# A change to a kernel

A Trainium2 kernel in Tile for eight cores. Each change is traced through the code before it is run; then its result is given, and at the end why.

## The reference

~~~python
import numpy as np
import jax
import jax.numpy as jnp
def _softmax(x, axis=-1):
    return jax.nn.softmax(x, axis=axis)
def _gelu(x):
    return jax.nn.gelu(x, approximate=True)
def _silu(x):
    return jax.nn.silu(x)
def _sigmoid(x):
    return jax.nn.sigmoid(x)
def _layernorm(x, axis=-1, eps=1e-5):
    m = jnp.mean(x, axis=axis, keepdims=True)
    v = jnp.var(x, axis=axis, keepdims=True)
    return (x - m) / jnp.sqrt(v + eps)
def _scatter_add(tgt, idx, src, axis=0):
    return tgt.at[idx].add(src)
def _segment_sum(src, seg, n):
    return jax.ops.segment_sum(src, seg, n)
kernel_name = 'mk_conv_preact_d1_conv_nhwc256_78d74f'
def setup_float32(seed: int = 0):
    np.random.seed(seed)
    _w = jnp.asarray
    def _rec_inputs():
        import jax
        import jax.numpy as jnp
        _gk = jax.random.key(0)
        x = -0.0003929 + 0.9999 * jax.random.normal(jax.random.fold_in(_gk, 1), (1, 256, 256, 256), jnp.float32)
        return x
    x = _rec_inputs()
    def _L0_conv_setup():
        import jax, jax.numpy as jnp
        import numpy as np
        EPS = 1e-05
        def _to_heads(x, B, s, i, h, d):
            return jnp.transpose(x.reshape(B, s, i, h, d), (0, 2, 3, 1, 4))
        key = jax.random.key(0)
        ks = jax.random.split(key, 8)
        B, s, i, c = (1, 256, 256, 256)
        h, d = (8, 32)
        m = jax.random.normal(ks[0], (B, s, i, c), dtype=jnp.float32)
        msa_mask = jnp.ones((B, s, i), dtype=jnp.float32)
        sc = 1.0 / np.sqrt(c)
        return {'m': m, 'msa_mask': msa_mask, 'ln_w': jnp.ones((c,), jnp.float32), 'ln_b': jnp.zeros((c,), jnp.float32), 'wq': jax.random.normal(ks[1], (h * d, c), jnp.float32) * sc, 'wk': jax.random.normal(ks[2], (h * d, c), jnp.float32) * sc, 'wv': jax.random.normal(ks[3], (h * d, c), jnp.float32) * sc, 'wg': jax.random.normal(ks[4], (h * d, c), jnp.float32) * sc, 'bg': jnp.zeros((h * d,), jnp.float32), 'wo': jax.random.normal(ks[5], (c, h * d), jnp.float32) * sc, 'bo': jnp.zeros((c,), jnp.float32)}
    _L0_conv_all = _L0_conv_setup()
    _L0_conv_in = {k: v for k, v in _L0_conv_all.items() if k in ('msa_mask', 'ln_w', 'ln_b', 'wq', 'wk', 'wv', 'wg', 'bg', 'wo', 'bo', )}
    del _L0_conv_all
    return {
        "x": x,
        "L0_conv_msa_mask": _L0_conv_in["msa_mask"],
        "L0_conv_ln_w": _L0_conv_in["ln_w"],
        "L0_conv_ln_b": _L0_conv_in["ln_b"],
        "L0_conv_wq": _L0_conv_in["wq"],
        "L0_conv_wk": _L0_conv_in["wk"],
        "L0_conv_wv": _L0_conv_in["wv"],
        "L0_conv_wg": _L0_conv_in["wg"],
        "L0_conv_bg": _L0_conv_in["bg"],
        "L0_conv_wo": _L0_conv_in["wo"],
        "L0_conv_bo": _L0_conv_in["bo"],
    }
def reference_float32(x, L0_conv_msa_mask, L0_conv_ln_w, L0_conv_ln_b, L0_conv_wq, L0_conv_wk, L0_conv_wv, L0_conv_wg, L0_conv_bg, L0_conv_wo, L0_conv_bo):
    import jax
    import jax.numpy as jnp
    def _L0_conv_ref(m, msa_mask, ln_w, ln_b, wq, wk, wv, wg, bg, wo, bo):
        import jax, jax.numpy as jnp
        import numpy as np
        EPS = 1e-05
        def _to_heads(x, B, s, i, h, d):
            return jnp.transpose(x.reshape(B, s, i, h, d), (0, 2, 3, 1, 4))
        B, s, i, c = m.shape
        hd = wq.shape[0]
        d = 32
        h = hd // d
        mu = jnp.mean(m, axis=-1, keepdims=True)
        var = jnp.mean(jnp.square(m - mu), axis=-1, keepdims=True)
        m_norm = (m - mu) * jax.lax.rsqrt(var + EPS) * ln_w + ln_b
        q = _to_heads(m_norm @ wq.T, B, s, i, h, d)
        k = _to_heads(m_norm @ wk.T, B, s, i, h, d)
        v = _to_heads(m_norm @ wv.T, B, s, i, h, d)
        gate = jax.nn.sigmoid(_to_heads(m_norm @ wg.T + bg, B, s, i, h, d))
        mk = jnp.transpose(msa_mask, (0, 2, 1)) > 0
        mv = mk.astype(q.dtype)[:, :, None, :, None]
        q = q * mv
        k = k * mv
        v = v * mv
        gate = gate * mv
        logits = jnp.einsum('bihqd,bihkd->bihqk', q, k) / jnp.sqrt(jnp.asarray(d, q.dtype))
        pair_mask = (mk[:, :, None, :] & mk[:, :, :, None])[:, :, None, :, :]
        logits = jnp.where(pair_mask, logits, jnp.asarray(-1000000000.0, q.dtype))
        attn = jax.nn.softmax(logits, axis=-1)
        o = jnp.einsum('bihqk,bihkd->bihqd', attn, v)
        o = o * gate * mv
        o = jnp.transpose(o, (0, 1, 3, 2, 4)).reshape(B, i, s, h * d)
        o = o @ wo.T + bo
        return jnp.transpose(o, (0, 2, 1, 3))
    def _gn(v, G=32, eps=1e-5):
        B_, H_, W_, C_ = v.shape
        g = v.reshape(B_, H_, W_, G, C_ // G)
        m = jnp.mean(g, axis=(1, 2, 4), keepdims=True)
        s = jnp.var(g, axis=(1, 2, 4), keepdims=True)
        return ((g - m) / jnp.sqrt(s + eps)).reshape(v.shape)
    def _ln_c(v, eps=1e-6):
        m = jnp.mean(v, axis=-1, keepdims=True)
        s = jnp.var(v, axis=-1, keepdims=True)
        return (v - m) / jnp.sqrt(s + eps)
    def _ln_t(v, eps=1e-5):
        m = jnp.mean(v, axis=-1, keepdims=True)
        s = jnp.var(v, axis=-1, keepdims=True)
        return (v - m) / jnp.sqrt(s + eps)
    def _to_tokens(v):
        B_, H_, W_, C_ = v.shape
        return v.reshape(B_, H_ * W_, C_)
    def _from_tokens(t, like):
        return t.reshape(like.shape)
    x = x + _L0_conv_ref(_gn(x), L0_conv_msa_mask, L0_conv_ln_w, L0_conv_ln_b, L0_conv_wq, L0_conv_wk, L0_conv_wv, L0_conv_wg, L0_conv_bg, L0_conv_wo, L0_conv_bo)
    return x
_drawn_inputs = setup_float32
def setup_float32(seed=0):
    import zlib
    import numpy as np
    out = dict(_drawn_inputs(seed))
    spreads = {'L0_conv_ln_w': (1.0, 0.2),
     'L0_conv_ln_b': (0.0, 0.1),
     'L0_conv_bg': (0.0, 2.0),
     'L0_conv_bo': (0.0, 0.1)}
    factors = {}
    for name, (base, spread) in spreads.items():
        noise = np.random.default_rng([zlib.crc32(name.encode()), seed]).standard_normal(out[name].shape)
        drawn = base * np.exp(spread * noise) if base else spread * noise
        out[name] = jnp.asarray(drawn.astype(out[name].dtype))
    for name, factor in factors.items():
        out[name] = (out[name] * factor).astype(out[name].dtype)
    return out
def setup_inputs():
    return {k: jnp.asarray(v).astype(jnp.bfloat16) for k, v in setup_float32(0).items()}
def reference(**inputs):
    out = reference_float32(**{k: v.astype(jnp.float32) for k, v in inputs.items()})
    return jax.tree.map(lambda v: v.astype(jnp.bfloat16), out)
~~~

## The kernel

This version passes the check below.

~~~python
from contextlib import ExitStack
from concourse import bass, mybir
from concourse.libnrt import (
    PhysicalAddress,
    get_dma_mask_from_physical,
    logical_to_physical_core_id,
)
from concourse.masks import make_block_diagonal, make_identity
BF = mybir.dt.bfloat16
F32 = mybir.dt.float32
ACT = mybir.ActivationFunctionType
ALU = mybir.AluOpType
AX = mybir.AxisListType
ENG = mybir.EngineType
POOL = ENG.Pool
GROUPS = [list(range(8))]
NCOL = 32
CC = 2
NCH = NCOL // CC
def input_shard_spec():
    return {
        "x": (None, None, ("core_a", "core_b", "hbm"), None),
        "L0_conv_msa_mask": (None, None, ("core_a", "core_b", "hbm")),
    }
def _phys(arm, rank):
    base = arm.logical - arm.logical % 8
    return logical_to_physical_core_id(base + rank, arm.node_id_4)
EXP_SHIFT = 48.0
LIM_A = (105.0 * 32.0 ** 0.5 / 256.0) ** 8
LIM_B = (15.0 / 16.0) ** 2 * 32.0
def kernel(tc, ins, outs):
    nc = tc.nc
    V, S, G, T = nc.vector, nc.scalar, nc.gpsimd, nc.tensor
    x = ins["x"][0]
    out = outs[0][0]
    pid = nc.sync.partition_id()
    with (
        tc.sbuf_pool(name="const", bufs=1) as cp,
        tc.sbuf_pool(name="big", bufs=1) as big,
        tc.sbuf_pool(name="work", bufs=2) as wk,
        tc.sbuf_pool(name="pt", bufs=3) as ptp,
        tc.psum_pool(name="po", bufs=1) as po,
        tc.psum_pool(name="pj", bufs=2) as pj,
        ExitStack() as stack,
    ):
        xs = big.tile([128, 2, NCOL, 256], BF, name="xs")
        xT = big.tile([128, 2, NCOL * 256], BF, name="xT")
        x2T = big.tile([128, 2, NCOL * 256], BF, name="x2T")
        Rbc = big.tile([128, 48 * 128], BF, name="Rbc")
        rdram = tc.dram_tile([48, 128], BF, name="rdram")
        xv = x.rearrange("(h p) i c -> p h i c", p=128)
        def ldx(lo, hi):
            nc.sync.dma_start(out=xs[:, :, lo:hi, :], in_=xv[:, :, lo:hi, :])
        ident_f = cp.tile([128, 128], F32, name="ident_f")
        gmat = cp.tile([128, 128], F32, name="gmat")
        ident = cp.tile([128, 128], BF, name="ident")
        ones_f = cp.tile([128, 128], F32, name="ones_f")
        ones_b = cp.tile([128, 1], BF, name="ones_b")
        V.memset(ones_b[:], 1.0)
        V.memset(ones_f[:], 1.0)
        make_identity(nc, ident_f[:])
        V.tensor_copy(ident[:], ident_f[:])
        make_block_diagonal(nc, gmat[:], 8)
        m32 = cp.tile([128, 128], F32, name="m32")
        make_block_diagonal(nc, m32[:], 32)
        m32b = cp.tile([128, 128], BF, name="m32b")
        nc.gpsimd.tensor_copy(m32b[:], m32[:])
        ordered = {ENG.PE, ENG.Activation, ENG.DVE}
        pooled = stack.enter_context(ExitStack())
        pooled.enter_context(tc.manual_schedule(engines={POOL}))
        manual = stack.enter_context(ExitStack())
        manual.enter_context(tc.manual_schedule(engines=ordered))
        clim = cp.tile([128, 4], F32, name="clim")
        actw = cp.tile([128, 1], F32, name="actw")
        S.activation(actw[:], ones_f[:, 0:1], ACT.Exp)
        for k, lim in enumerate((LIM_A, LIM_B)):
            V.memset(clim[:, 2 * k : 2 * k + 2], 1.0 / lim)
        nhalf = cp.tile([128, 64], F32, name="nhalf")
        V.memset(nhalf[:], -0.5)
        names = ["wq", "wk", "wg", "wv", "wo"]
        wn = {}
        vecs = {}
        for n in names:
            wn[n] = cp.tile([128, 2, 256], BF, name="wn_" + n)
        for n in ["ln_w", "ln_b", "bo"]:
            vecs[n] = cp.tile([128, 256], BF, name="vec_" + n)
        def ldvec(n):
            nc.sync.dma_start(
                out=vecs[n][:],
                in_=ins["L0_conv_" + n][:].rearrange("(o c) -> o c", o=1).to_broadcast([128, 256]),
            )
        def ldw(n):
            nc.sync.dma_start(out=wn[n][:], in_=ins["L0_conv_" + n].rearrange("(a p) c -> p a c", p=128))
        bg = cp.tile([128, 2], BF, name="bg")
        mraw = cp.tile([128, 2, NCOL], BF, name="mraw")
        ldx(0, 4)
        ldx(4, 8)
        ldvec("ln_w")
        ldw("wq")
        ldw("wk")
        ldx(8, 16)
        ldw("wg")
        ldw("wv")
        ldvec("bo")
        ldx(16, 24)
        ldx(24, 32)
        ldvec("ln_b")
        ldw("wo")
        with nc.allow_non_contiguous_dma(reason="tiny bias"):
            nc.sync.dma_start(out=bg[:], in_=ins["L0_conv_bg"][:].rearrange("(a p) -> p a", p=128))
        nc.sync.dma_start(out=mraw[:], in_=ins["L0_conv_msa_mask"][0].rearrange("(h p) i -> p h i", p=128))
        mk = cp.tile([128, 2, NCOL], F32, name="mk")
        weff = cp.tile([128, 2, 4, 256], BF, name="weff")
        woT = cp.tile([128, 2, 256], BF, name="woT")
        wcT = cp.tile([128, 2, 4, 256], F32, name="wcT")
        bias_q = cp.tile([128, 2], F32, name="bias_q")
        bias_g = cp.tile([128, 2], F32, name="bias_g")
        bias_v = cp.tile([128, 2], F32, name="bias_v")
        bv_row = cp.tile([128, 256], F32, name="bv_row")
        part = cp.tile([128, 4], F32, name="part")
        gath = cp.tile([128, 8, 4], F32, name="gath")
        Rb = cp.tile([128, 64], BF, name="Rb")
        lin = cp.tile([128, 2, 2], BF, name="lin")
        qd = cp.tile([128, 2], BF, name="qd")
        cb = cp.tile([128, 2], F32, name="cb")
        negm = cp.tile([128, 2], F32, name="negm")
        wcb = cp.tile([128, 2, 2, 256], BF, name="wcb")
        crow = cp.tile([128, 4], F32, name="crow")
        gam = cp.tile([128, 2], F32, name="gam")
        colfix = cp.tile([128, NCOL], F32, name="colfix")
        sall = cp.tile([128, NCOL, 16], F32, name="sall")
        gms = cp.tile([128, 4, 128], BF, name="gms")
        n1s = cp.tile([128, 4, 128], BF, name="n1s")
        n2s = cp.tile([128, 4, 128], F32, name="n2s")
        bqb = cp.tile([128, 2], BF, name="bqb")
        def cert_gram(bank):
            gm = bank().rearrange("p (m t) -> p m t", m=4)
            for wi in range(2):
                for a in range(2):
                    for c in range(2):
                        w = wcb[:, c, wi, a * 128 : a * 128 + 128]
                        T.matmul(gm[:, 2 * wi + a, :], lhsT=w, rhs=w, start=(c == 0), stop=(c == 1))
            return gm
        def cert_mask(gm):
            V.tensor_tensor(gms[:], gm, m32[:].unsqueeze(1).to_broadcast([128, 4, 128]), ALU.mult)
        def cert_n1(bank):
            n1 = bank().rearrange("p (m t) -> p m t", m=4)
            for a in range(2):
                T.matmul(n1[:, a, :], lhsT=gms[:, a, :], rhs=gms[:, 2 + a, :], start=True, stop=True)
                T.matmul(n1[:, 2 + a, :], lhsT=gms[:, 2 + a, :], rhs=gms[:, a, :], start=True, stop=True)
            S.activation(n1s[:], n1, ACT.Copy)
        def cert_n2(bank):
            n2 = bank().rearrange("p (m t) -> p m t", m=4)
            for a in range(2):
                T.matmul(n2[:, a, :], lhsT=n1s[:, 2 + a, :], rhs=n1s[:, a, :], start=True, stop=True)
                T.matmul(n2[:, 2 + a, :], lhsT=n1s[:, a, :], rhs=n1s[:, 2 + a, :], start=True, stop=True)
            S.activation(n2s[:], n2, ACT.Copy)
        def cert_tr():
            for a in range(2):
                junk = wk.tile([128, 256], BF, name="junk")
                V.scalar_tensor_tensor(
                    junk[:, 0:128], n2s[:, a, :], 1.0, n2s[:, 2 + a, :], ALU.mult, ALU.mult,
                    accum_out=crow[:, a : a + 1],
                )
        def cert_y(bank):
            y = bank()
            for a in range(2):
                T.matmul(y[:, a : a + 1], lhsT=gms[:, 2 + a, :], rhs=bqb[:, a : a + 1], start=True, stop=True)
            S.activation(crow[:, 2:4], y[:, 0:2], ACT.Copy)
            G.tensor_tensor(crow[:, 2:4], crow[:, 2:4], bias_q[:], ALU.mult)
        def cert_fin():
            tb = pj.tile([128, 4], F32, name="tbc", tag="pj")
            T.matmul(tb[:, 0:4], lhsT=m32[:], rhs=crow[:], start=True, stop=True)
            S.activation(crow[:], tb[:, 0:4], ACT.Copy)
            G.tensor_tensor(crow[:], crow[:], clim[:], ALU.mult)
            G.tensor_scalar(crow[:], crow[:], 1.0, 1.0, ALU.is_le, ALU.mult)
            G.tensor_tensor(gam[:], crow[:, 0:2], crow[:, 2:4], ALU.mult)
        def ln_mm(t0, n, into=None):
            if into is None:
                into = pj.tile([128, 32 * n], F32, name="st", tag="pj")[:]
            st = into.rearrange("p (n r w) -> p n r w", r=16, w=2)
            for j in range(n):
                sl = slice((t0 + j) * 128, (t0 + j) * 128 + 128)
                for c in range(2):
                    T.matmul(
                        st[:, j], lhsT=xT[:, c, sl], rhs=lin[:, c, :].unsqueeze(1).to_broadcast([128, 16, 2]),
                        start=(c == 0), stop=False, skip_group_check=True,
                    )
                for c in range(2):
                    T.matmul(
                        st[:, j, :, 1], lhsT=x2T[:, c, sl], rhs=qd[:, c : c + 1].to_broadcast([128, 16]),
                        start=False, stop=(c == 1), skip_group_check=True,
                    )
            return st[:, :, 0, :]
        def ln_fin(st, t0, n):
            mu = cp.tile([128, n], F32, name="mu%d" % t0)
            V.tensor_scalar(mu[:], st[:, :, 0], 1.0 / 256, cb[:, 0:1], ALU.mult, ALU.add)
            e2 = cp.tile([128, n], F32, name="e2_%d" % t0)
            V.tensor_scalar(e2[:], st[:, :, 1], 1.0 / 256, cb[:, 1:2], ALU.mult, ALU.add)
            V.tensor_tensor(mu[:], mu[:], mu[:], ALU.mult)
            V.tensor_tensor(e2[:], e2[:], mu[:], ALU.subtract)
            V.tensor_scalar(e2[:], e2[:], 0.0, 1e-5, ALU.max, ALU.add)
            return e2
        def ln_pow(e2, off, t0, w):
            G.tensor_tensor(Rb[:, t0 : t0 + w], e2[:, off : off + w], nhalf[:, 0:w], ALU.pow)
        def z_psum(ch):
            tok = slice(ch * 512, ch * 512 + 512)
            rp = pj.tile([128, 512], F32, name="rp", tag="pj")
            for j in range(4):
                t = ch * 4 + j
                T.matmul(
                    rp[:, j * 128 : j * 128 + 128], lhsT=Rb[:, t : t + 1].to_broadcast([128, 128]),
                    rhs=ident[:], start=True, stop=True,
                )
            for c in range(2):
                V.scalar_tensor_tensor(xT[:, c, tok], xT[:, c, tok], negm[:, c : c + 1], rp[:], ALU.add, ALU.mult)
        def add_bo(i, eng=G):
            eng.tensor_tensor(
                xs[:, :, i, :], xs[:, :, i, :], vecs["bo"][:].unsqueeze(1).to_broadcast([128, 2, 256]), ALU.add
            )
        with (
            tc.psum_pool(name="ps1", bufs=4) as ps1,
            tc.collective(replica_groups=GROUPS, shared_outs=[gath[:]], sems=1) as cc,
        ):
            sqp = cp.tile([128, 2, 8], F32, name="sqp")
            acc = po.tile([128, 2, 512], F32, name="o")
            sx = [acc[:, h, 0:1] for h in range(2)]
            def bank():
                return ps1.tile([128, 512], F32, name="tp")[:]
            def bank_bf():
                return bank().bitcast(BF).rearrange("p (a b) -> p a b", a=2)
            wls = {}
            def prep_w(wi, n):
                wl = wk.tile([128, 2, 256], F32, name="wl", bufs=4)
                wls[wi] = wl
                rs = wk.tile([128, 2], F32, name="rs")
                for a in range(2):
                    V.scalar_tensor_tensor(
                        wl[:, a, :], wn[n][:, a, :], 1.0, vecs["ln_w"][:], ALU.mult, ALU.mult, accum_out=rs[:, a : a + 1]
                    )
                V.tensor_scalar(rs[:], rs[:], -1.0 / 256, None, ALU.mult)
                for a in range(2):
                    G.tensor_scalar(wl[:, a, :], wl[:, a, :], rs[:, a : a + 1], 1.0, ALU.add, ALU.mult)
            def prep_bias(n):
                dst = {"wq": bias_q, "wg": bias_g, "wv": bias_v}.get(n)
                if dst is not None:
                    for a in range(2):
                        junk = wk.tile([128, 256], BF, name="junk")
                        V.scalar_tensor_tensor(
                            junk[:], wn[n][:, a, :], 1.0, vecs["ln_b"][:], ALU.mult, ALU.mult,
                            accum_out=dst[:, a : a + 1],
                        )
            def prep_t(wi):
                wl = wls[wi]
                for a in range(2):
                    tp = ps1.tile([128, 2, 128], F32, name="tpw", tag="tp")
                    for b in range(2):
                        T.transpose(tp[:, b, :], wl[:, a, b * 128 : b * 128 + 128], ident_f[:])
                    S.activation(wcT[:, :, wi, a * 128 : a * 128 + 128], tp[:], ACT.Copy)
            def prep_g():
                prep_bias("wg")
                V.tensor_tensor(bias_g[:], bias_g[:], bg[:], ALU.add)
                V.tensor_scalar(bias_g[:], bias_g[:], 0.5, None, ALU.mult)
            def prep_wo():
                for a in range(2):
                    tp = bank_bf()[:, :, 0:128]
                    for b in range(2):
                        T.transpose(tp[:, b, :], wn["wo"][:, a, b * 128 : b * 128 + 128], ident[:])
                    S.activation(woT[:, :, a * 128 : a * 128 + 128], tp, ACT.Copy, scale=0.5)
            def prep_bv():
                tp = bank()
                for a in range(2):
                    T.matmul(
                        tp[:, a * 128 : a * 128 + 128], lhsT=bias_v[:, a : a + 1].to_broadcast([128, 128]),
                        rhs=ident_f[:], start=True, stop=True,
                    )
                tb = tp[:, 256:320]
                T.matmul(tb, lhsT=ones_f[:], rhs=mk[:].rearrange("p a b -> p (a b)"), start=True, stop=True)
                S.activation(bv_row[:], tp[:, 0:256], ACT.Copy)
                return tb
            def prep_colfix(tb):
                V.tensor_reduce(colfix[:], tb.rearrange("p (a b) -> p b a", a=2), AX.X, ALU.add)
                V.tensor_scalar(colfix[:], colfix[:], 0.5, None, ALU.is_lt)
            warm = bank_bf()
            for j in range(28):
                T.transpose(warm[:, j % 2, 0:128], ident[:], ident[:])
            for g in range(NCOL // 2):
                tp = bank_bf()
                for j in range(4):
                    col, h = 2 * g + j // 2, j % 2
                    for c in range(2):
                        T.transpose(tp[:, c, j * 128 : j * 128 + 128], xs[:, h, col, c * 128 : c * 128 + 128], ident[:])
                        T.matmul(
                            sx[c], lhsT=xs[:, h, col, c * 128 : c * 128 + 128], rhs=ones_b[:],
                            start=(g == 0 and j == 0), stop=(g == NCOL // 2 - 1 and j == 3),
                        )
                V.tensor_copy(xT[:, :, g * 512 : g * 512 + 512], tp)
                if g % 2 == 1:
                    for c in range(2):
                        sl = slice((g - 1) * 512, (g + 1) * 512)
                        acc = sqp[:, c, g // 2 : g // 2 + 1]
                        if c == 1 and g >= 13:
                            V.scalar_tensor_tensor(
                                x2T[:, c, sl], xT[:, c, sl], 1.0, xT[:, c, sl], ALU.mult, ALU.mult, accum_out=acc
                            )
                        else:
                            S.activation(x2T[:, c, sl], xT[:, c, sl], ACT.Square, accum_out=acc)
                if g in (4, 5, 6, 7):
                    prep_w(g - 4, names[g - 4])
                if 10 <= g < 13:
                    add_bo(2 * g - 20)
                    add_bo(2 * g - 19)
            for c in range(2):
                V.tensor_copy(part[:, c : c + 1], sx[c])
            V.tensor_reduce(part[:, 2:4], sqp[:], AX.X, ALU.add)
            inc = cc.remote_dma_broadcast_einops(gath[:], part[:], remote_sem=cc.sems[0], repeat="R p f -> S p R f")
            for wi in range(2):
                prep_t(wi)
                G.tensor_copy(wcb[:, :, wi, :], wcT[:, :, wi, :])
            prep_wo()
            prep_bias("wq")
            cc.wait_inc(cc.sems[0], inc, acquire=[gath[:]])
            tot = cp.tile([128, 4], F32, name="tot")
            V.tensor_reduce(tot[:], gath[:].rearrange("p r f -> p f r"), AX.X, ALU.add)
            gs = pj.tile([128, 4], F32, name="gs", tag="pj")
            T.matmul(gs[:], lhsT=gmat[:], rhs=tot[:], start=True, stop=True)
            for wi in range(2, 4):
                prep_t(wi)
            prep_bias("wv")
            V.tensor_scalar(mk[:], mraw[:], 0.0, None, ALU.is_gt)
            tbk = prep_bv()
            gm = cert_gram(bank)
            ngrp = 1.0 / (8 * 65536)
            mom = cp.tile([128, 4], F32, name="mom")
            V.tensor_scalar(mom[:], gs[:], ngrp, None, ALU.mult)
            V.tensor_scalar(negm[:], mom[:, 0:2], -1.0, None, ALU.mult)
            var = cp.tile([128, 2], F32, name="var")
            V.tensor_tensor(var[:], mom[:, 0:2], mom[:, 0:2], ALU.mult)
            V.tensor_tensor(var[:], mom[:, 2:4], var[:], ALU.subtract)
            V.tensor_scalar(var[:], var[:], 0.0, 1e-5, ALU.max, ALU.add)
            av = cp.tile([128, 2], F32, name="av")
            G.tensor_tensor(av[:], var[:], nhalf[:, 0:2], ALU.pow)
            am = cp.tile([128, 2], F32, name="am")
            t2 = cp.tile([128, 2], F32, name="t2")
            G.tensor_copy(bqb[:], bias_q[:])
            cst = cp.tile([128, 2, 2], F32, name="cst")
            csum = cp.tile([128, 2], F32, name="csum")
            V.tensor_copy(lin[:, :, 0], av[:])
            V.tensor_tensor(qd[:], av[:], av[:], ALU.mult)
            V.tensor_tensor(am[:], av[:], negm[:], ALU.mult)
            V.scalar_tensor_tensor(lin[:, :, 1], am[:], 2.0, av[:], ALU.mult, ALU.mult)
            V.tensor_copy(cst[:, 0, :], am[:])
            V.tensor_tensor(cst[:, 1, :], am[:], am[:], ALU.mult)
            V.tensor_reduce(csum[:], cst[:], AX.X, ALU.add)
            cert_mask(gm)
            prep_colfix(tbk)
            cps = pj.tile([128, 2], F32, name="cps", tag="pj")
            st0 = ln_mm(0, 4)
            T.matmul(cps[:], lhsT=ones_f[:], rhs=csum[:], start=True, stop=True)
            st1 = ln_mm(4, 12, bank()[:, 0:384])
            V.tensor_scalar(cb[:], cps[:], 1.0 / 256, None, ALU.mult)
            e20 = ln_fin(st0, 0, 4)
            ln_pow(e20, 0, 0, 4)
            cert_n1(bank)
            cert_y(bank)
            for c in range(2):
                V.tensor_scalar(weff[:, c, 0:2, :], wcT[:, c, 0:2, :], av[:, c : c + 1], None, ALU.mult)
            prep_g()
            z_psum(0)
            cert_n2(bank)
            st2 = ln_mm(16, 16, po.tile([128, 2, 512], F32, name="o")[:, 0, :])
            cert_tr()
            e21 = ln_fin(st1, 4, 12)
            for c in range(2):
                V.tensor_scalar(weff[:, c, 2:4, :], wcT[:, c, 2:4, :], av[:, c : c + 1], None, ALU.mult)
        Rbc8 = cp.tile([128, 8 * 128], BF, name="Rbc8")
        rdram8 = tc.dram_tile([8, 128], BF, name="rdram8")
        def send_r8():
            rT = pj.tile([8, 128], BF, name="rT", tag="pj")
            T.transpose(rT[:], Rb[:, 8:16], ident[:])
            rTs = cp.tile([8, 128], BF, name="rTs8")
            V.tensor_copy(rTs[:], rT[:])
            nc.sync.dma_start(out=rdram8[:], in_=rTs[:])
            nc.sync.dma_start(
                out=Rbc8[:].rearrange("p (a t) -> p a t", t=128),
                in_=rdram8[:].unsqueeze(0).to_broadcast([128, 8, 128]),
            )
        def send_r(g):
            rT = pj.tile([16, 128], BF, name="rT", tag="pj")
            T.transpose(rT[:], Rb[:, 16 + 16 * g : 32 + 16 * g], ident[:])
            rTs = cp.tile([16, 128], BF, name="rTs%d" % g)
            V.tensor_copy(rTs[:], rT[:])
            nc.sync.dma_start(out=rdram[g * 16 : g * 16 + 16, :], in_=rTs[:])
            nc.sync.dma_start(
                out=Rbc[:, g * 2048 : g * 2048 + 2048].rearrange("p (a t) -> p a t", t=128),
                in_=rdram[g * 16 : g * 16 + 16, :].unsqueeze(0).to_broadcast([128, 16, 128]),
            )
        with tc.psum_pool(name="pl", bufs=1) as pl:
            o5 = out.rearrange("(h p) (r i) c -> p r h i c", h=2, r=8)
            chunks = {}
            x2f = x2T[:].rearrange("p a b -> p (a b)")
            lands = [x2f[:, k * 7168 : (k + 1) * 7168].rearrange("p (r w) -> p r w", r=7) for k in range(2)]
            clands = [x2f[:, k * 3584 : (k + 1) * 3584].rearrange("p (r w) -> p r w", r=7) for k in range(4)]
            def do_z(ch):
                tok = slice(ch * 512, ch * 512 + 512)
                if ch < 2:
                    z_psum(ch)
                else:
                    rb = Rbc if ch >= 4 else Rbc8
                    rs = slice((ch - 4 if ch >= 4 else ch - 2) * 512, (ch - 3 if ch >= 4 else ch - 1) * 512)
                    for c in range(2):
                        G.tensor_scalar(xT[:, c, tok], xT[:, c, tok], negm[:, c : c + 1], 1.0, ALU.add, ALU.mult)
                        G.tensor_tensor(xT[:, c, tok], xT[:, c, tok], rb[:, rs], ALU.mult)
            def start_chunk(ch):
                d = {}
                d["qT"] = wk.tile([128, 2, 512], BF, name="qT")
                d["kT"] = wk.tile([128, 2, 512], BF, name="kT")
                d["gt"] = wk.tile([128, 2, 512], BF, name="gt", bufs=3)
                d["va"] = []
                chunks[ch] = d
            guarded = [True]
            def proj(ch, wi, a):
                d = chunks[ch]
                tok = slice(ch * 512, ch * 512 + 512)
                ps = pj.tile([128, 512], F32, name="ps", tag="pj")
                for c in range(2):
                    T.matmul(
                        ps[:], lhsT=weff[:, c, wi, a * 128 : a * 128 + 128], rhs=xT[:, c, tok],
                        start=(c == 0), stop=(c == 1),
                    )
                if wi == 0:
                    if guarded[0]:
                        V.tensor_scalar(
                            d["qT"][:, a, :], ps[:], bias_q[:, a : a + 1], gam[:, a : a + 1], ALU.add, ALU.mult
                        )
                    else:
                        V.tensor_scalar(d["qT"][:, a, :], ps[:], bias_q[:, a : a + 1], None, ALU.add)
                elif wi == 1:
                    V.tensor_copy(d["kT"][:, a, :], ps[:])
                else:
                    S.activation(d["gt"][:, a, :], ps[:], ACT.Tanh, bias=bias_g[:, a : a + 1], scale=0.5)
            def vproj(ch, col):
                i = ch * CC + col
                ps = pj.tile([128, 2, 256], F32, name="psv", tag="pj")
                for kt in range(2):
                    sl = slice(i * 256 + kt * 128, i * 256 + kt * 128 + 128)
                    for c in range(2):
                        T.matmul(ps[:, kt, :], lhsT=xT[:, c, sl], rhs=weff[:, c, 3, :], start=(c == 0), stop=(c == 1))
                vt = wk.tile([128, 2, 256], BF, name="vt")
                V.tensor_tensor(vt[:], ps[:], bv_row[:].unsqueeze(1).to_broadcast([128, 2, 256]), ALU.add)
                v = wk.tile([128, 2, 8, 33], BF, name="v", bufs=4)
                for kt in range(2):
                    G.tensor_scalar(
                        v[:, kt, :, 0:32], vt[:, kt, :].rearrange("p (h d) -> p h d", d=32),
                        mk[:, kt, i : i + 1], 1.0, ALU.mult, ALU.mult,
                    )
                G.tensor_copy(v[:, :, :, 32], mk[:, :, i : i + 1].to_broadcast([128, 2, 8]))
                chunks[ch]["va"].append(v)
            ITEMS = ("q0", "g0", "k0", "q1", "k1", "g1", "v0", "v1")
            def item(ch, name):
                if name[0] == "v":
                    vproj(ch, int(name[1]))
                else:
                    proj(ch, "qkg".index(name[0]), int(name[1]))
            def a_item(ch, n):
                if n == 0:
                    start_chunk(ch)
                item(ch, ITEMS[n])
            pts = {}
            def logits(c, hg):
                d = chunks[c // 2]
                cb0 = (c % 2) * 256
                lg = pl.tile([128, 4, 2, 256], F32, name="lg")
                for kt in range(2):
                    ks = cb0 + kt * 128
                    for j in range(4):
                        r = 32 * j
                        T.matmul(
                            lg[:, j, kt, :], lhsT=d["kT"][r : r + 32, hg, ks : ks + 128],
                            rhs=d["qT"][r : r + 32, hg, cb0 : cb0 + 256], start=True, stop=True,
                        )
                pt = ptp.tile([128, 4, 2, 256], BF, name="pt")
                S.activation(pt[:], lg[:], ACT.Exp, bias=-EXP_SHIFT, scale=32.0 ** -0.5)
                pts[c, hg] = pt
            otiles = {}
            def av_mm(c, hg):
                if hg == 0:
                    otiles[c] = po.tile([128, 2, 512], F32, name="o")
                o = otiles[c]
                v = chunks[c // 2]["va"][c % 2]
                p = pts.pop((c, hg))
                for j in range(4):
                    h = 4 * hg + j
                    for qt in range(2):
                        for kt in range(2):
                            T.matmul(
                                o[:, qt, h * 33 : h * 33 + 33], lhsT=p[:, j, kt, qt * 128 : qt * 128 + 128],
                                rhs=v[:, kt, h, :], start=(kt == 0), stop=(kt == 1),
                            )
            ons = {}
            def norm(c):
                o = otiles[c]
                ov = o[:, :, 0:264].rearrange("p q (h e) -> p q h e", e=33)
                s1 = sall[:, c, :].rearrange("p (q h) -> p q h", q=2)
                V.tensor_scalar(s1, ov[:, :, :, 32], 1e-37, colfix[:, c : c + 1], ALU.max, ALU.add)
                rr = wk.tile([128, 2, 8], F32, name="rr")
                V.reciprocal(rr[:], s1)
                on = wk.tile([128, 2, 8, 32], BF, name="on")
                V.tensor_tensor(on[:], ov[:, :, :, 0:32], rr[:].unsqueeze(3).to_broadcast([128, 2, 8, 32]), ALU.mult)
                ons[c] = on
            ogs = {}
            def transp(c):
                on = ons.pop(c)
                oT = otiles.pop(c)[:, :, 384:512].bitcast(BF)
                onf = on[:].rearrange("p q h d -> p q (h d)")
                for hg in range(2):
                    for qt in range(2):
                        T.transpose(oT[:, hg, qt * 128 : qt * 128 + 128], onf[:, qt, hg * 128 : hg * 128 + 128], ident[:])
                og = wk.tile([128, 2, 256], BF, name="og")
                cb0 = (c % 2) * 256
                V.tensor_tensor(og[:], chunks[c // 2]["gt"][:, :, cb0 : cb0 + 256], oT, ALU.mult)
                ogs[c] = og
            lastv = {}
            def last_av():
                c = NCOL - 1
                o = pl.tile([128, 4, 2, 256], F32, name="lg")[:, 0:2, 0, 0:132]
                v = chunks[c // 2]["va"][c % 2]
                p = pts.pop((c, 1))
                for j in range(4):
                    for qt in range(2):
                        for kt in range(2):
                            T.matmul(
                                o[:, qt, j * 33 : j * 33 + 33], lhsT=p[:, j, kt, qt * 128 : qt * 128 + 128],
                                rhs=v[:, kt, 4 + j, :], start=(kt == 0), stop=(kt == 1),
                            )
                return o
            def last_norm(hg, o):
                c = NCOL - 1
                ov = o.rearrange("p q (h e) -> p q h e", e=33)
                s1 = sall[:, c, hg * 8 : hg * 8 + 8].rearrange("p (q h) -> p q h", q=2)
                V.tensor_scalar(s1, ov[:, :, :, 32], 1e-37, colfix[:, c : c + 1], ALU.max, ALU.add)
                rr = wk.tile([128, 2, 4], F32, name="rrh")
                V.reciprocal(rr[:], s1)
                on = wk.tile([128, 2, 4, 32], BF, name="onh")
                V.tensor_tensor(on[:], ov[:, :, :, 0:32], rr[:].unsqueeze(3).to_broadcast([128, 2, 4, 32]), ALU.mult)
                lastv[hg] = on
            def last_t(hg):
                c = NCOL - 1
                cb0 = (c % 2) * 256
                oT = pj.tile([128, 256], BF, name="oTh", tag="pj")
                onf = lastv.pop(hg)[:].rearrange("p q h d -> p q (h d)")
                for qt in range(2):
                    T.transpose(oT[:, qt * 128 : qt * 128 + 128], onf[:, qt, :], ident[:])
                if hg == 0:
                    ogs[c] = wk.tile([128, 2, 256], BF, name="og")
                V.tensor_tensor(ogs[c][:, hg, :], chunks[c // 2]["gt"][:, hg, cb0 : cb0 + 256], oT[:], ALU.mult)
            fins = {}
            def outproj(c):
                og = ogs.pop(c)
                ch = c // 2
                n = 1 if guarded[0] and ch >= NCH - 2 else CC
                lo = c % n
                if lo == 0:
                    fins[ch] = wk.tile([128, 2, CC * 256], BF, name="fin", bufs=3)
                fin = fins[ch]
                f = pj.tile([128, 2, 256], F32, name="f", tag="pj")
                for qt in range(2):
                    for hg in range(2):
                        T.matmul(f[:, qt, :], lhsT=og[:, hg, qt * 128 : qt * 128 + 128], rhs=woT[:, hg, :], start=(hg == 0), stop=(hg == 1))
                for qt in range(2):
                    V.scalar_tensor_tensor(
                        fin[:].rearrange("p a b -> p (a b)")[:, (qt * n + lo) * 256 : (qt * n + lo + 1) * 256], f[:, qt, :], mk[:, qt, c : c + 1], xs[:, qt, c, :], ALU.mult, ALU.add
                    )
                if lo == n - 1:
                    send(c - lo, n, fin[:].rearrange("p a b -> p (a b)")[:, 0 : n * 512])
            def send(i0, n, fv):
                w = n * 512
                stream = None if n == CC else "tail%d" % (i0 % 2)
                land = lands[(i0 // CC) % 2] if n == CC else clands[i0 % 4]
                with tc.collective(replica_groups=GROUPS, shared_outs=[land], sems=1, alternate_barrier_sems=True, stream=stream) as cc:
                    for arm in tc.SwitchCoreId([POOL], n=256):
                        r = arm.logical % 8
                        dphys = _phys(arm, 0)
                        dst = PhysicalAddress.from_phys(dphys, node_id=arm.node_id_4)
                        if r == 0:
                            cc.wait_entry_barrier(synchronizes=[land])
                            total = sum(get_dma_mask_from_physical(_phys(arm, q), dphys).bit_count() for q in range(1, 8))
                            cc.wait_inc(cc.sems[0], total, acquire=[land])
                        else:
                            cc.remote_dma(
                                land[:, r - 1, 0:w], fv, remote_sem=cc.sems[0], pid=dst.pnc, routing_id=dst.rid,
                                dma_engine_mask=get_dma_mask_from_physical(arm.pa.phys, dphys),
                            )
                nc.sync.dma_start(
                    out=o5[:, 0, :, i0 : i0 + n, :], in_=fv.rearrange("p (h i c) -> p h i c", h=2, i=n), cond=pid < 1
                )
                for h in range(2):
                    nc.sync.dma_start(
                        out=o5[:, 1:8, h, i0 : i0 + n, :],
                        in_=land[:, :, h * n * 256 : (h + 1) * n * 256].rearrange("p r (i c) -> p r i c", i=n),
                        cond=pid < 1,
                    )
            smin = cp.tile([128, 2], F32, name="smin")
            gath2 = cp.tile([128, 8, 2], F32, name="gath2")
            okt = cp.tile([128, 1], F32, name="okt")
            slow = cp.tile([1, 1], mybir.dt.int32, name="slow")
            def share_flags():
                V.tensor_reduce(smin[:, 1:2], sall[:, NCOL - 1, :], AX.X, ALU.min)
                V.scalar_tensor_tensor(smin[:], smin[:], 1e-30, gam[:], ALU.is_ge, ALU.mult)
                with tc.collective(replica_groups=GROUPS, shared_outs=[gath2[:]], sems=1) as cc:
                    inc = cc.remote_dma_broadcast_einops(
                        gath2[:], smin[:], remote_sem=cc.sems[0], repeat="R p f -> S p R f"
                    )
                    cc.wait_inc(cc.sems[0], inc, acquire=[gath2[:]])
            def read_flags():
                V.tensor_reduce(okt[:], gath2[:].rearrange("p r f -> p (r f)"), AX.X, ALU.add)
                tot = pj.tile([128, 1], F32, name="tot", tag="pj")
                T.matmul(tot[:], lhsT=ones_f[:], rhs=okt[:], start=True, stop=True)
                V.tensor_scalar(slow[:], tot[0:1, :], 2047.5, None, ALU.is_lt)
                return nc.values_load(slow[:], min_val=0, max_val=1)
            def logits_max(c, hg):
                d = chunks[c // 2]
                cb0 = (c % 2) * 256
                lg = pl.tile([128, 4, 2, 256], F32, name="lg")
                for qt in range(2):
                    qs = cb0 + qt * 128
                    for j in range(4):
                        r = 32 * j
                        T.matmul(
                            lg[:, j, qt, :], lhsT=d["qT"][r : r + 32, hg, qs : qs + 128],
                            rhs=d["kT"][r : r + 32, hg, cb0 : cb0 + 256], start=True, stop=True,
                        )
                lv = lg[:].rearrange("p j q k -> p (j q) k")
                ls = Rbc[:, 0:4096].bitcast(F32).rearrange("p (a k) -> p a k", k=256)
                mb = maskrow[c]
                V.tensor_tensor(ls, lv, mb[:].unsqueeze(1).to_broadcast([128, 8, 256]), ALU.add)
                mx = wk.tile([128, 8], F32, name="mx")
                V.tensor_reduce(mx[:], ls, AX.X, ALU.max)
                V.tensor_tensor(ls, ls, mx[:].unsqueeze(2).to_broadcast([128, 8, 256]), ALU.subtract)
                pq = x2f[:, 14336:16384].rearrange("p (j q k) -> p j q k", j=4, q=2)
                S.activation(pq.rearrange("p j q k -> p (j q k)"), ls.rearrange("p a k -> p (a k)"), ACT.Exp, scale=32.0 ** -0.5)
                lt = pl.tile([128, 4, 2, 256], F32, name="lg")
                pt = ptp.tile([128, 4, 2, 256], BF, name="pt")
                for j in range(4):
                    lb = lt[:, j].rearrange("p a b -> p (a b)").bitcast(BF)[:, 0:512].rearrange("p (a b) -> p a b", a=2)
                    for kt in range(2):
                        for qt in range(2):
                            T.transpose(
                                lb[:, kt, qt * 128 : qt * 128 + 128], pq[:, j, qt, kt * 128 : kt * 128 + 128], ident[:]
                            )
                    V.tensor_copy(pt[:, j], lb)
                pts[c, hg] = pt
            maskrow = {}
            def mask_row(c):
                mb = wk.tile([128, 256], F32, name="maskrow")
                tp = pj.tile([128, 256], F32, name="tpm", tag="pj")
                for kt in range(2):
                    T.matmul(
                        tp[:, kt * 128 : kt * 128 + 128], lhsT=mk[:, kt, c : c + 1].to_broadcast([128, 128]),
                        rhs=ident_f[:], start=True, stop=True,
                    )
                V.tensor_scalar(mb[:], tp[:], -1.0, 1e30, ALU.add, ALU.mult)
                maskrow[c] = mb
            def recompute():
                guarded[0] = False
                for ch in range(NCH):
                    start_chunk(ch)
                    for n in ITEMS:
                        item(ch, n)
                    gt = chunks[ch]["gt"]
                    V.tensor_scalar(gt[:], gt[:], 1.0, None, ALU.add)
                    for c in range(ch * CC, ch * CC + CC):
                        mask_row(c)
                        for hg in range(2):
                            logits_max(c, hg)
                            av_mm(c, hg)
                        norm(c)
                        transp(c)
                        outproj(c)
            def gate1(ch):
                gt = chunks[ch]["gt"]
                V.tensor_scalar(gt[:], gt[:], 1.0, None, ALU.add)
            manual.close()
            start_chunk(0)
            item(0, "k0")
            cert_fin()
            item(0, "q0")
            item(0, "k1")
            logits(0, 0)
            item(0, "q1")
            ln_pow(e21, 0, 4, 4)
            ln_pow(e21, 4, 8, 8)
            item(0, "v0")
            logits(0, 1)
            item(0, "v1")
            send_r8()
            z_psum(1)
            item(0, "g0")
            start_chunk(1)
            item(1, "k0")
            logits(1, 0)
            item(1, "q0")
            item(0, "g1")
            e22 = ln_fin(st2, 16, 16)
            ln_pow(e22, 0, 16, 16)
            do_z(2)
            av_mm(0, 0)
            item(1, "k1")
            av_mm(0, 1)
            item(1, "q1")
            logits(1, 1)
            gate1(0)
            norm(0)
            transp(0)
            av_mm(1, 0)
            logits(2, 0)
            item(1, "v0")
            outproj(0)
            item(1, "g0")
            st2 = ln_mm(32, 16)
            e23 = ln_fin(st2, 32, 16)
            ln_pow(e23, 0, 32, 16)
            av_mm(1, 1)
            logits(2, 1)
            norm(1)
            item(1, "v1")
            send_r(0)
            item(1, "g1")
            gate1(1)
            transp(1)
            av_mm(2, 0)
            logits(3, 0)
            do_z(3)
            start_chunk(2)
            item(2, "q0")
            st2 = ln_mm(48, 16)
            e24 = ln_fin(st2, 48, 16)
            ln_pow(e24, 0, 48, 16)
            item(2, "k0")
            outproj(1)
            av_mm(2, 1)
            logits(3, 1)
            norm(2)
            item(2, "q1")
            send_r(1)
            transp(2)
            item(2, "k1")
            av_mm(3, 0)
            item(2, "g0")
            outproj(2)
            item(2, "g1")
            add_bo(6, V)
            for c in range(4, NCOL + 1):
                if c == NCOL - 2:
                    manual.close()
                    pooled.close()
                if c in (4, NCOL - 2):
                    manual.enter_context(tc.manual_schedule(engines=ordered))
                ch = c // 2
                live = c < NCOL
                more = live and ch + 1 < NCH
                n0 = (c % 2) * 4
                if live and c > 0:
                    logits(c, 0)
                if more and c > 1:
                    a_item(ch + 1, n0)
                if live:
                    av_mm(c - 1, 1)
                    norm(c - 1)
                if c == 4:
                    logits(c, 1)
                if more:
                    a_item(ch + 1, n0 + 1)
                    a_item(ch + 1, n0 + 2)
                if more and c % 2 == 0 and 2 <= c and ch + 2 < NCH:
                    do_z(ch + 2)
                if c == 4:
                    send_r(2)
                    item(2, "v0")
                if live and c > 4:
                    logits(c, 1)
                if live:
                    transp(c - 1)
                if c == NCOL - 1:
                    V.tensor_reduce(smin[:, 0:1], sall[:, 0 : NCOL - 1, :].rearrange("p a b -> p (a b)"), AX.X, ALU.min)
                if more:
                    a_item(ch + 1, n0 + 3)
                if live:
                    av_mm(c, 0)
                if c == NCOL - 1:
                    last_norm(0, otiles[c][:, :, 0:132])
                    last_norm(1, last_av())
                    last_t(0)
                outproj(c - 1)
                if c == NCOL - 1:
                    last_t(1)
                    share_flags()
                if c == 4:
                    item(2, "v1")
                if live and c % 2 == 0:
                    gate1(ch)
                if live and c + 3 < NCOL:
                    add_bo(c + 3, V if c % 2 else G)
            with tc.If(read_flags() > 0):
                recompute()
~~~

## The check

Each version is built for the chip and then run in the instruction-level simulator with its race detector on. The run must end, and the outputs must be finite and agree with the reference within bounds. A version can fail by a data race, a semaphore race, a deadlock, NaN or inf, wrong values, a read of memory that it has not written, or a refusal by the build. The simulator fills memory that was never written with NaN and refuses most reads of bytes that still belong to an earlier tile. Tile gives a tile its slot at its first write; tiles of one tag take their slots in the order in which the code first writes them, while other ready work may be reordered; a deadlock over slots is found when the kernel is built.

## Change 1, to the kernel above

~~~diff
--- before.py
+++ after.py
@@ -686,76 +686,117 @@
             cert_fin()
             item(0, "q0")
             item(0, "k1")
+            item(0, "q1")
             logits(0, 0)
-            item(0, "q1")
             ln_pow(e21, 0, 4, 4)
             ln_pow(e21, 4, 8, 8)
             item(0, "v0")
             logits(0, 1)
-            item(0, "v1")
             send_r8()
             z_psum(1)
+            item(0, "v1")
             item(0, "g0")
             start_chunk(1)
             item(1, "k0")
             logits(1, 0)
             item(1, "q0")
             item(0, "g1")
+            item(1, "q1")
             e22 = ln_fin(st2, 16, 16)
             ln_pow(e22, 0, 16, 16)
             do_z(2)
             av_mm(0, 0)
             item(1, "k1")
             av_mm(0, 1)
-            item(1, "q1")
             logits(1, 1)
+            logits(2, 0)
             gate1(0)
+            item(1, "v0")
             norm(0)
+            st2 = ln_mm(32, 16)
             transp(0)
+            e23 = ln_fin(st2, 32, 16)
             av_mm(1, 0)
-            logits(2, 0)
-            item(1, "v0")
-            outproj(0)
-            item(1, "g0")
-            st2 = ln_mm(32, 16)
-            e23 = ln_fin(st2, 32, 16)
             ln_pow(e23, 0, 32, 16)
             av_mm(1, 1)
+            item(1, "g0")
+            outproj(0)
             logits(2, 1)
             norm(1)
+            transp(1)
+            item(1, "g1")
+            send_r(0)
+            gate1(1)
+            av_mm(2, 0)
             item(1, "v1")
-            send_r(0)
-            item(1, "g1")
-            gate1(1)
-            transp(1)
-            av_mm(2, 0)
             logits(3, 0)
             do_z(3)
             start_chunk(2)
             item(2, "q0")
             st2 = ln_mm(48, 16)
             e24 = ln_fin(st2, 48, 16)
-            ln_pow(e24, 0, 48, 16)
+            outproj(1)
             item(2, "k0")
-            outproj(1)
             av_mm(2, 1)
             logits(3, 1)
+            ln_pow(e24, 0, 48, 16)
             norm(2)
-            item(2, "q1")
             send_r(1)
             transp(2)
             item(2, "k1")
+            item(2, "q1")
             av_mm(3, 0)
             item(2, "g0")
             outproj(2)
             item(2, "g1")
             add_bo(6, V)
-            for c in range(4, NCOL + 1):
-                if c == NCOL - 2:
-                    manual.close()
-                    pooled.close()
-                if c in (4, NCOL - 2):
-                    manual.enter_context(tc.manual_schedule(engines=ordered))
+            manual.enter_context(tc.manual_schedule(engines=ordered))
+            logits(4, 0)
+            start_chunk(3)
+            item(3, "q0")
+            av_mm(3, 1)
+            norm(3)
+            do_z(4)
+            item(3, "g0")
+            logits(4, 1)
+            item(2, "v0")
+            transp(3)
+            send_r(2)
+            item(3, "q1")
+            item(3, "k0")
+            av_mm(4, 0)
+            outproj(3)
+            item(2, "v1")
+            gate1(2)
+            add_bo(7, G)
+            logits(5, 0)
+            item(3, "k1")
+            av_mm(4, 1)
+            item(3, "g1")
+            norm(4)
+            item(3, "v0")
+            logits(5, 1)
+            add_bo(8, V)
+            transp(4)
+            item(3, "v1")
+            outproj(4)
+            logits(6, 0)
+            start_chunk(4)
+            item(4, "q0")
+            av_mm(5, 0)
+            av_mm(5, 1)
+            norm(5)
+            item(4, "k0")
+            do_z(5)
+            logits(6, 1)
+            transp(5)
+            item(4, "q1")
+            item(4, "g0")
+            av_mm(6, 0)
+            outproj(5)
+            gate1(3)
+            add_bo(9, G)
+            def column(c):
                 ch = c // 2
                 live = c < NCOL
                 more = live and ch + 1 < NCH
@@ -767,17 +808,12 @@
                 if live:
                     av_mm(c - 1, 1)
                     norm(c - 1)
-                if c == 4:
-                    logits(c, 1)
                 if more:
                     a_item(ch + 1, n0 + 1)
                     a_item(ch + 1, n0 + 2)
                 if more and c % 2 == 0 and 2 <= c and ch + 2 < NCH:
                     do_z(ch + 2)
-                if c == 4:
-                    send_r(2)
-                    item(2, "v0")
-                if live and c > 4:
+                if live:
                     logits(c, 1)
                 if live:
                     transp(c - 1)
@@ -795,11 +831,46 @@
                 if c == NCOL - 1:
                     last_t(1)
                     share_flags()
-                if c == 4:
-                    item(2, "v1")
                 if live and c % 2 == 0:
                     gate1(ch)
                 if live and c + 3 < NCOL:
                     add_bo(c + 3, V if c % 2 else G)
+            column(7)
+            for ch in range(4, 15):
+                c = CC * ch
+                logits(c, 0)
+                start_chunk(ch + 1)
+                item(ch + 1, "q0")
+                av_mm(c - 1, 1)
+                norm(c - 1)
+                item(ch + 1, "g0")
+                item(ch + 1, "k0")
+                if ch + 2 < NCH:
+                    do_z(ch + 2)
+                logits(c, 1)
+                transp(c - 1)
+                gate1(ch)
+                item(ch + 1, "q1")
+                av_mm(c, 0)
+                outproj(c - 1)
+                add_bo(c + 3, G)
+                logits(c + 1, 0)
+                item(ch + 1, "k1")
+                av_mm(c, 1)
+                norm(c)
+                item(ch + 1, "g1")
+                item(ch + 1, "v0")
+                logits(c + 1, 1)
+                transp(c)
+                item(ch + 1, "v1")
+                av_mm(c + 1, 0)
+                outproj(c)
+                if c + 4 < NCOL:
+                    add_bo(c + 4, V)
+            manual.close()
+            pooled.close()
+            manual.enter_context(tc.manual_schedule(engines=ordered))
+            for c in range(NCOL - 2, NCOL + 1):
+                column(c)
             with tc.If(read_flags() > 0):
                 recompute()
~~~

### Trace

1. The hunks, in order.
 - Opening: `item(0, "q1")` moves ahead of `logits(0, 0)`, and `item(0, "v1")` moves behind `z_psum(1)`. Both touch tag "pj" and the qT and v slots.
 - Middle: `item(1, "q1")`, `logits(2, 0)`, `ln_mm(32, 16)`, `transp(1)`, `outproj(0)`, `outproj(1)` and `ln_pow(e24, ...)` move. These touch tags "o", "lg", "pt", "og", "pj", and the landing area in x2T.
 - Columns 4 to 6 and their items are written out after `manual.enter_context`. `send_r(2)`, `do_z(4)` and `do_z(5)` are placed there.
 - The old loop body becomes `column(c)` without its `c == 4` branches. It is called for 7, 30, 31 and 32.
 - A new loop `for ch in range(4, 15)` handles columns 8 to 29. `manual.close()` and `pooled.close()` follow it.
 - No tile shape, pool size or semaphore is altered.

2. Does every column get each stage once?
 - Logits: 0 to 6 are written out, `column(7)` gives 7, and the loop gives c and c + 1 for c = 8, 10, ..., 28, so 8 to 29. Then come 30 and 31.
 - Values: `av_mm(6, 1)` falls in `column(7)` and `av_mm(7, 1)` opens ch = 4. The middle trip ch = 9 (c = 18) runs (17,1), (18,0), (18,1), (19,0). The last trip ends with (29,0), and `column(30)` runs (29,1).
 - norm, transp and outproj: 0 to 5 written out, except that norm(6) and its successors come in `column(7)`. The loop covers 7 to 28 and the tail 29 to 31. Columns 0 to 30 of `sall` are therefore complete before the `smin` reduction over them in `column(31)`.

3. Are the projections complete? Chunk 3 gets q0, g0, q1, k0, k1, g1, v0, v1 explicitly. Chunk 4 gets q0, k0, q1, g0 explicitly. In `column(7)`, `n0 = 4` gives `ITEMS[4:8]`, which is k1, g1, v0, v1. `start_chunk(4)` is not repeated, because `a_item` calls it only for n == 0. Each loop trip gives all eight items of ch + 1, so chunks 5 to 15. In every chunk v0 precedes v1, so `["va"][c % 2]` indexes correctly.

4. Is some normalised input missing? `do_z` runs for 2, 3, 4, 5, then for 6 to 15 in trips ch = 4 to 13. `column(7)` skips it, since 7 is odd. `do_z(4)` precedes `item(4, "q0")`, `do_z(5)` precedes trip 4's `item(5, "q0")`, and `do_z(ch + 2)` is one trip ahead of its readers.
 The scale rows: `do_z(4)` to `do_z(7)` read group 0 of Rbc, from `send_r(0)`, which follows `ln_pow(e22, 0, 16, 16)`. Group 1 reads Rb columns 32 to 47. `send_r(1)` follows `ln_pow(e23, 0, 32, 16)`. Group 2 needs columns 48 to 63. `ln_pow(e24, 0, 48, 16)` is later than before but still ahead of `send_r(2)`. Each moved read has its writer ahead of it.

5. Is bo added to every column before its output? `add_bo` covers 0 to 5 in the preparation, then 6, 7, 8, 9, and `column(7)` adds 10. Trip c adds c + 3 and c + 4: 11 and 12 at c = 8, 29 and 30 at c = 26, 31 at c = 28, where `if c + 4 < NCOL` drops 32. No repeats and no gaps.

6. Is the gate incremented once and in time? `gate1(1)` follows `item(1, "g1")` and precedes `transp(2)`. `gate1(2)` precedes `transp(4)`, `gate1(3)` precedes `transp(6)`, and `gate1(ch)` inside a trip sits between `transp(c - 1)` and `transp(c)`. `column(30)` does 15. Settled.

7. The "o" tag has one buffer of two banks. Could `av_mm(c, 0)` be written before the earlier tile's last reader? The statistics tile `st2` from the preparation is read by `ln_fin(st2, 16, 16)` before `av_mm(0, 0)`. Afterwards every `av_mm(c, 0)` follows `transp(c - 1)`: `transp(0)` then `av_mm(1, 0)`, `transp(5)` then `av_mm(6, 0)`, `transp(c)` then `av_mm(c + 1, 0)`. The moved `ln_mm(32, 16)` uses "pj", not "o". Between it and its `ln_fin` stands only `transp(0)`, which takes no "pj" tile.

8. The "pt" tag has three buffers. After `logits(2, 0)` the live ones are (1,0), (1,1), (2,0): exactly three, with (0,0) and (0,1) consumed above. After `logits(6, 0)` the live ones are (5,0), (5,1), (6,0): three again. `logits(6, 1)` follows both `av_mm(5, ...)` calls. Loop trips hold at most three. No tile waits on a consumer that stands later in the code.

9. Two qT and kT slots: chunk 3 overwrites chunk 1's, whose last reader `logits(3, 1)` comes earlier. Chunk 4's first write follows `logits(5, 1)`. In a trip, chunk ch + 1 replaces chunk ch - 1, whose `logits(2ch - 1, 1)` belongs to the preceding trip, or to `column(7)`.
 Four v slots: column 4 follows `av_mm(0, 1)`, column 7 follows `av_mm(3, 1)`, and in a trip column c + 3 follows `av_mm(c - 1, 1)`. Three gt slots: chunk 4's g0 follows `transp(3)`. Two og slots: each outproj precedes the next-but-one transp. All hold.

10. Landing area: `lands[0]` is flat 0 to 7167 of x2T, which overlaps tokens 4096 to 7167 of the first half, read by `ln_mm(32, 16)` and `ln_mm(48, 16)`. Could peers write there early? The first send is in `outproj(1)`, since `outproj(0)` has lo = 0 with n = 2. It still stands after `ln_mm(48, 16)`, and the collective that is opened there names the range in `shared_outs=[land]`. `lands[1]` is first used by `outproj(3)`, later still.

11. Pool keeps program order. `outproj(1)`'s wait on Pool now precedes `ln_pow(e24, ...)`. Does that send depend on it? It needs fin, hence og of columns 0 and 1 and chunk 0 data, none of which uses Rb columns 48 to 63. All eight cores run the same order, and send order is unchanged: 1, 3, 5, ..., 27, then 28 onwards. `outproj(28)` was inside the pooled region before and still is. No cycle appears.

12. New operands: none. Engines and shapes are those of the helpers. `column` assigns only its own locals.

13. Weighing: the riskiest new access is the third live "pt" tile at `logits(2, 0)`, closed by `av_mm(0, 1)` standing before it. Next is the x2T reuse, closed by `outproj(1)` still following `ln_mm(48, 16)`. The forecast is that this reordering should keep every value and every slot order and pass. What remains open is the builder's free scheduling in the opening part.

Verdict before the run: it passes the check (chance of passing: 88 in 100).

### Result

The version passed the check.

## Why change 1 passed

A near version gave wrong values:

~~~text
AssertionError: relative error 8.291595e-01 > 2e-2
assert 0.8291594962477455 < 0.02
~~~

From that version to this one:

~~~diff
--- before.py
+++ after.py
@@ -693,7 +693,7 @@
             item(0, "v0")
             logits(0, 1)
-            item(0, "v1")
             send_r8()
             z_psum(1)
+            item(0, "v1")
             item(0, "g0")
             start_chunk(1)
@@ -729,6 +729,6 @@
             gate1(1)
             av_mm(2, 0)
+            item(1, "v1")
             logits(3, 0)
-            item(1, "v1")
             do_z(3)
             start_chunk(2)
@@ -797,10 +797,5 @@
             gate1(3)
             add_bo(9, G)
-            for c in range(7, 12):
-                if c == NCOL - 2:
-                    manual.close()
-                    pooled.close()
-                if c == NCOL - 2:
-                    manual.enter_context(tc.manual_schedule(engines=ordered))
+            def column(c):
                 ch = c // 2
                 live = c < NCOL
@@ -841,2 +836,41 @@
                 if live and c + 3 < NCOL:
                     add_bo(c + 3, V if c % 2 else G)
+            column(7)
+            for ch in range(4, 15):
+                c = CC * ch
+                logits(c, 0)
+                start_chunk(ch + 1)
+                item(ch + 1, "q0")
+                av_mm(c - 1, 1)
+                norm(c - 1)
+                item(ch + 1, "g0")
+                item(ch + 1, "k0")
+                if ch + 2 < NCH:
+                    do_z(ch + 2)
+                logits(c, 1)
+                transp(c - 1)
+                gate1(ch)
+                item(ch + 1, "q1")
+                av_mm(c, 0)
+                outproj(c - 1)
+                add_bo(c + 3, G)
+                logits(c + 1, 0)
+                item(ch + 1, "k1")
+                av_mm(c, 1)
+                norm(c)
+                item(ch + 1, "g1")
+                item(ch + 1, "v0")
+                logits(c + 1, 1)
+                transp(c)
+                item(ch + 1, "v1")
+                av_mm(c + 1, 0)
+                outproj(c)
+                if c + 4 < NCOL:
+                    add_bo(c + 4, V)
+            manual.close()
+            pooled.close()
+            manual.enter_context(tc.manual_schedule(engines=ordered))
+            for c in range(NCOL - 2, NCOL + 1):
+                column(c)
+            with tc.If(read_flags() > 0):
+                recompute()
~~~

The place most likely to break was the hand-written schedule's coverage: every column must reach `send`. Printed lines keep it. Columns 0 to 5 are projected out explicitly, `column(7)` does `outproj(6)`, the loop `for ch in range(4, 15)` does 7 to 28, and `for c in range(NCOL - 2, NCOL + 1)` does 29 to 31, with `share_flags()`. `read_flags` and `recompute` follow.

The near version stops at `for c in range(7, 12)`. Its last `outproj(10)` opens chunk 5's pair (`lo` 0, `n` 2), so only columns 0 to 9 are sent, leaving 22 of 32 unsent. If unsent columns read as zero and columns carry similar energy, the relative error is the square root of 22/32, 0.8292; the message says 0.82916. That is a match by arithmetic; the message names no columns. The near version also lacks the final check, because the last hunk adds it. The deciding rule comes from the code: `outproj` stores only when `lo == n - 1`, so each column needs its call.

Slot reuse also holds: at `logits(2, 0)` the three "pt" buffers hold (1,0), (1,1) and (2,0), because `av_mm(0, 1)` stands before. A chip run is not run.

The trace in hindsight. The forecast was right. Steps 2 to 6 decided it: they count logits, values, projections, gate and `add_bo` over all 32 columns, which is exactly what the near version cut short. Recounted, they hold: loop logits 8 to 29, outputs 7 to 28, `do_z` 6 to 15, `add_bo` 11 to 31. Step 8's "at most three" for loop trips is a loose bound, since a trip holds two. Step 11's "wait on Pool" is loose as well: `cc.wait_inc` in `send` only declares that a count will come and holds no engine, so what stands in Pool's order there includes the switch with its entry barrier and its sends.

The pass settles, for the simulator, step 13's doubt about "free scheduling in the opening part" and step 11's Pool order. No step rests on left-out lines.

To carry over. When a loop over columns is replaced by written-out stages plus a shorter loop, list each stage's calls over every index, including the paired call that triggers the store, and the tail after the loop.
